# A change to a kernel

A Trainium2 kernel in raw Bass. Each change is traced through the code before it is run; then its result is given, and at the end why.

## The inputs

From the reference program:

~~~python
kernel_name = 'mk_perceiver_d1_seqx_r2_18a80c'
~~~

The reference program's inputs, by name, type and shape:

~~~text
x: float32 [4, 128, 512]
ctx_768: float32 [4, 2048, 384]
L0_xattn_Wq: float32 [512, 512]
L0_xattn_bq: float32 [512]
L0_xattn_Wk: float32 [384, 512]
L0_xattn_bk: float32 [512]
L0_xattn_Wv: float32 [384, 512]
L0_xattn_bv: float32 [512]
L0_attn_W_dq: float32 [512, 128]
L0_attn_W_uq: float32 [128, 512]
L0_attn_q_ln_g: float32 [128]
L0_attn_q_ln_b: float32 [128]
L0_attn_W_dkv: float32 [512, 128]
L0_attn_W_ukv: float32 [128, 1024]
L0_attn_kv_ln_g: float32 [128]
L0_attn_kv_ln_b: float32 [128]
L0_attn_W_o: float32 [512, 512]
L0_ffn_gate_w: float32 [16, 512]
L0_ffn_bias_e: float32 [16]
L0_ffn_up_w: float32 [16, 256, 512]
L0_ffn_down_w: float32 [16, 512, 256]
L0_ffn_shared_up: float32 [1024, 512]
L0_ffn_shared_down: float32 [512, 1024]
~~~

## The kernel

This version passes the check below. Parts that the changes do not touch are left out, as marked.

~~~python
from contextlib import ExitStack
import numpy as np
import concourse.bass as bass
from concourse import mybir
P = 128
F32 = mybir.dt.float32
F32R = mybir.dt.float32r
U8 = mybir.dt.uint8
ALU = mybir.AluOpType
ACT = mybir.ActivationFunctionType
AX = mybir.AxisListType
SHARED_BLOCKS = 4
def layer_program(nc, x, ctx_in, wq, wkT, wv, wd, wu, woT, experts, bq, bk, bv, gate, bias_e,
                  gammas_betas, out):
    NB, S, D = x.shape
    NKEY, TD = ctx_in.shape[1:]
    DC = D // P
    TC = TD // P
    CHUNK = 512
    KT = CHUNK // P
    NCH = NKEY // CHUNK
    G = NB * NCH
    HEADS = 16
    DH = D // HEADS
    ROWS = P // DH
    HT = HEADS // ROWS
    NX = experts.shape[0]
    NE = gate.shape[2]
    NSH = NX - NE
    IC = 2
    HALF = DC * IC * P
    T = NB * S
    GROUPS, PER, TOP_GROUPS, TOP_K, ROUTED_SCALE = 4, 4, 2, 4, 2.5
    EPS = 1e-5
    XSCALE = float(D) ** -0.5
    HSCALE = float(DH) ** -0.5
    RING = 8
    NW = 6
    W_Q, W_K, W_V, W_D, W_U, W_O = range(NW)
    assert S == P and HALF == IC * D and NE == GROUPS * PER and wd.shape[2] == 2 * P
    assert NB == 4 and HT == 4 and ROWS == 4 and NCH == KT == 4 and NSH == SHARED_BLOCKS
    with ExitStack() as es:
        def sb(name, shape, dt=F32):
            return es.enter_context(nc.sbuf_tensor(name, shape, dt))
        def sem(name):
            return es.enter_context(nc.semaphore(name))
        ident = sb("ident", [P, P])
        upper = sb("upper", [P, P])
        lowest = sb("lowest", [P, 1])
# ... lines 50 to 60 left out
        res = sb("res", [P, NB, D])
# ... lines 62 to 64 left out
        raw = sb("raw", [P, 2, 2 * HALF])
        UW = sb("UW", [P, 4 * HALF], F32R)
        DW = sb("DW", [P, 4 * HALF], F32R)
# ... lines 68 to 71 left out
        stats = sb("stats", [P, 3 * NB, 6])
# ... lines 73 to 86 left out
        hmax = sb("hmax", [P, NB, HEADS])
        hnb = sb("hnb", [P, NB, HEADS])
        hden = sb("hden", [P, NB, HEADS])
        hrd = sb("hrd", [P, NB, HEADS])
        wq_h, wq_l = UW[:, 0:2 * HALF], UW[:, 2 * HALF:4 * HALF]
        wk_h, wk_l = DW[:, 0:DC * TD], DW[:, DC * TD:2 * DC * TD]
        c_h = UW[:, 0:2 * T].rearrange("p (g t) -> p g t", g=2)
        c_l = UW[:, 2 * T:4 * T].rearrange("p (g t) -> p g t", g=2)
        oT_h, oT_l = DW[:, 0:TD], DW[:, TD:2 * TD]
        wd_h, wd_l = DW[:, 2 * HALF:3 * HALF], DW[:, 3 * HALF:4 * HALF]
# ... lines 97 to 99 left out
        RING_B, CT_B, QK_B, S_B, WT_B = RING * KT * TD * 4, 4 * TC * CHUNK * 4, 2 * TC * T * 4, 2 * NKEY * 4, 2 * CHUNK * 4
        sb("arena", [P, (RING_B + CT_B + QK_B + S_B + WT_B) // 4])
        ring_at = start
        ct_at = ring_at + RING_B
        qk_at = ct_at + CT_B
        s_at = qk_at + QK_B
        wt_at = s_at + S_B
        def at(name, shape, offset, dt=F32):
            return nc.alloc_sbuf_tensor_at(name, shape, dt, offset=offset)
# ... lines 109 to 117 left out
        wu_w = at("wu_w", [P, 2, 3 * D], qk_at, F32R)
        QT = at("QT", [P, HT, T], ring_at)
        KTr = at("KTr", [P, HT, T], ring_at + 8192)
        V = at("V", [P, NB, D], ring_at + 16384)
        hwT = at("hwT", [P, ROWS, HT * P], ring_at + 24576)
        masked_at = at("masked_at", [P, 2, HT * P], ring_at + 32768, U8)
        aT = at("aT", [P, 2, HT * P], ring_at + 34816, F32R)
        hw = at("hw", [P, 2, ROWS, HT * P], s_at)
# ... lines 126 to 147 left out
        cw_dram = nc.dram_tensor("cw_dram", (NE, T), F32, kind="Internal").ap()
        bank = [es.enter_context(nc.psum_tensor(f"bank{i}", [P, 512], F32)) for i in range(8)]
        x_in, small_in = sem("x_in"), sem("small_in")
# ... lines 151 to 153 left out
        w_hi, w_lo = sem("w_hi"), sem("w_lo")
        u_hi, u_lo, d_hi, d_lo = sem("u_hi"), sem("u_lo"), sem("d_hi"), sem("d_lo")
        var_ok, rstd_ok, xn_ok, xT_mm, xhi_ok, xlo_ok = (sem(n) for n in ("var_ok", "rstd_ok", "xn_ok", "xT_mm", "xhi_ok", "xlo_ok"))
# ... lines 157 to 161 left out
        oT_mm, oThi_ok, oTlo_ok, att_mm, down_mm, var2_ok, rstd2_ok, cqn_ok, cqT_mm, cf_ok, chi_ok, clo_ok = (sem(n) for n in (
            "oT_mm", "oThi_ok", "oTlo_ok", "att_mm", "down_mm", "var2_ok", "rstd2_ok", "cqn_ok", "cqT_mm", "cf_ok", "chi_ok", "clo_ok"))
        qkv_mm, qkv_act, qkv_dve, hs_mm, hnb_ok, exp_ok, hrd_ok, hw_ok, hwT_mm, hwT_ok, a_mm, ahi_ok, alo_ok, wo_mm = (sem(n) for n in (
            "qkv_mm", "qkv_act", "qkv_dve", "hs_mm", "hnb_ok", "exp_ok", "hrd_ok", "hw_ok", "hwT_mm", "hwT_ok", "a_mm", "ahi_ok", "alo_ok", "wo_mm"))
# ... lines 166 to 170 left out
        NSMALL = 7
        PAIRS = (NX - 2 - NSH) // 2
        def tok(b):
            return slice(b * S, (b + 1) * S)
        STEPS = G + 11
        def batch_at(step, first):
            b, r = divmod(step - first, NCH)
            return b if r == 0 and 0 <= b < NB else None
        block = es.enter_context(nc.Block())
        @block.sync
        def _(sp):
            sp.dma_start(res[:, 0:1, :], x[0:1].rearrange("b s d -> s b d")).then_inc(x_in, 16)
            sp.dma_start(raw[:, 0, :], wq[:, :, :].rearrange("p c n -> p (c n)")).then_inc(raw_in[0], 16)
            sp.dma_start(res[:, 1:NB, :], x[1:NB].rearrange("b s d -> s b d")).then_inc(x_in, 16)
            sp.dma_start(raw[:, 1, 0:DC * TD], wkT[:, :, :].rearrange("p c n -> p (c n)")).then_inc(raw_in[1], 16)
            sp.dma_start(bq_s[:], bq).then_inc(small_in, 16)
            sp.dma_start(bk_s[:], bk).then_inc(small_in, 16)
            sp.dma_start(bv_s[:], bv.partition_broadcast(P)).then_inc(small_in, 16)
            sp.dma_start(gate_s[:], gate).then_inc(small_in, 16)
            sp.dma_start(bias_s[:], bias_e.partition_broadcast(P)).then_inc(small_in, 16)
            for i in range(2):
                sp.dma_start(gb_s[:, i, :], gammas_betas[:, i, :]).then_inc(small_in, 16)
            def load_chunk(g):
                b, c = divmod(g, NCH)
                if g >= RING:
                    sp.wait_ge(o_mm, g - RING + 1)
                src = ctx_in[b, c * CHUNK:(c + 1) * CHUNK, :].rearrange("(p k) t -> p k t", k=KT)
                sp.dma_start(ring[:, g % RING], src).then_inc(ctx_at[g % RING], 16)
            def load_item(n, src, cols):
                sp.wait_ge(w_lo, n - 1)
                sp.dma_start(raw[:, n % 2, 0:cols], src.rearrange("p c n -> p (c n)")).then_inc(raw_in[n % 2], 16)
            for g in range(RING):
                load_chunk(g)
                if g == 3:
                    load_item(W_V, wv, TC * D)
                if g == 5:
                    load_item(W_D, wd, DC * 2 * P)
            load_item(W_U, wu, 3 * D)
            load_item(W_O, woT, DC * D)
            for g in range(RING, G):
                load_chunk(g)
            def load_expert(e, parity):
                sp.dma_start(raw[:, parity, :], experts[bass.ds(e, 1)].rearrange("e p n -> p (e n)")).then_inc(raw_in[parity], 16)
            sp.wait_ge(w_lo, NW - 1)
            load_expert(0, 0)
            sp.wait_ge(w_lo, NW)
            load_expert(1, 1)
            def load_next(e, parity):
                sp.wait_ge(u_lo, e + 1)
                sp.wait_ge(d_lo, e + 1)
                load_expert(e + 2, parity)
            for e in range(NSH):
                load_next(e, e % 2)
            sp.wait_ge(cwT_ok, 1)
            sp.dma_start(cw_dram, cwT[:, :]).then_inc(cw_out, 16)
            sp.wait_ge(cw_out, 16)
            for i in range(4):
                k = NE // 4
                sp.dma_start(cwb[:, i * k:(i + 1) * k, :], cw_dram[i * k:(i + 1) * k, :].partition_broadcast(P)).then_inc(cwb_in[i], 16)
            with sp.Fori(0, PAIRS) as i:
                for p in range(2):
                    load_next(i * 2 + NSH + p, p)
            for b in range(NB):
                sp.wait_ge(y_ok, b + 1)
                sp.dma_start(out[b], y[:, b, :]).then_inc(y_out, 16)
            sp.wait_ge(y_out, 16 * NB)
        @block.gpsimd
        def _(pool):
            nc.gpsimd.memset(ident[:], 0.0).then_inc(pool_link, 1)
            nc.gpsimd.memset(upper[:], 0.0).then_inc(pool_link, 1)
            nc.gpsimd.memset(earlier[:], 1.0).then_inc(pool_link, 1)
            nc.gpsimd.memset(lowest[:], -3.4e38).then_inc(consts, 1)
            nc.gpsimd.memset(mhalf[:], -0.5).then_inc(consts, 1)
            pool.wait_ge(pool_link, 3)
            nc.gpsimd.affine_select(out=ident[:], in_=ident[:], compare_op=ALU.not_equal, fill=1.0, base=0,
                                    pattern=[[-1, P]], channel_multiplier=1).then_inc(consts, 1)
            nc.gpsimd.affine_select(out=upper[:], in_=upper[:], compare_op=ALU.is_ge, fill=1.0, base=0,
                                    pattern=[[-1, P]], channel_multiplier=1).then_inc(consts, 1)
            nc.gpsimd.affine_select(out=earlier[:], in_=earlier[:], compare_op=ALU.is_gt, fill=0.0, base=0,
                                    pattern=[[1, NE], [-1, NE]], channel_multiplier=0).then_inc(consts, 1)
            pool.wait_ge(consts, 5)
            def inverse_root(n):
                pool.wait_ge(var_ok, n + 1)
                nc.gpsimd.tensor_tensor(rstd[:, n:n + 1], var[:, n:n + 1], mhalf[:, 0:1], ALU.pow).then_inc(rstd_ok, 1)
            for n in range(NB):
                inverse_root(n)
            for step in range(STEPS):
                if (b := batch_at(step, 11)) is not None:
                    inverse_root(NB + b)
                if (b := batch_at(step, 13)) is not None:
                    pool.wait_ge(var2_ok, b + 1)
                    nc.gpsimd.tensor_tensor(rstd2[:, b, :], var2[:, b, :], mhalf[:, 0:2], ALU.pow).then_inc(rstd2_ok, 1)
            for b in range(NB + 1):
                if b < NB:
                    for r in range(ROWS):
                        pool.wait_ge(hrd_ok, b * ROWS + r + 1)
                        w3 = hw[:, b % 2, r, :].rearrange("p (j k) -> p j k", j=HT)
                        rd = hrd[:, b, r * HT:(r + 1) * HT].unsqueeze(2).to_broadcast([P, HT, P])
                        nc.gpsimd.tensor_tensor(w3, w3, rd, ALU.mult).then_inc(hw_ok, 1)
                if b >= 1:
                    inverse_root(2 * NB + b - 1)
        @block.scalar
        def _(act_e):
            copy = nc.scalar.copy
            def item_hi(n, dst, cols):
                act_e.wait_ge(raw_in[n % 2], 16 * (n // 2 + 1))
                copy(dst, raw[:, n % 2, 0:cols]).then_inc(w_hi, 1)
            def up_hi(pair, p):
                act_e.wait_ge(raw_in[p], (pair + NW // 2 + 1) * 16)
                copy(u_w[p][0], raw[:, p, 0:HALF]).then_inc(u_hi, 1)
            def down_hi(e, p):
                copy(d_w[p][0], raw[:, p, HALF:2 * HALF]).then_inc(d_hi, 1)
            def rows_hi(n, src):
                act_e.wait_ge(xT_mm, n + 1)
                copy(xT_h[:, :, tok(n % NB)], src[:, :].rearrange("p (c t) -> p c t", c=DC)).then_inc(xhi_ok, 1)
# ... lines 286 to 297 left out
            for step in range(STEPS):
# ... lines 299 to 309 left out
                if step == 19:
                    act_e.wait_ge(s_mm, G)
                    item_hi(W_U, wu_w[:, 0, :], 3 * D)
                if step == 21:
                    item_hi(W_O, wo_w[:, 0, :], DC * D)
                if (b := batch_at(step, 14)) is not None:
                    act_e.wait_ge(cf_ok, b + 1)
                    copy(c_h[:, :, tok(b)], cf[:, :, :]).then_inc(chi_ok, 1)
                if (b := batch_at(step, 12)) is not None:
                    rows_hi(NB + b, bank[7])
# ... lines 320 to 326 left out
                if 0 <= g < G:
                    act_e.wait_ge(wT_mm, g + 1)
                    if g >= 2:
                        act_e.wait_ge(o_mm, g - 1)
                    copy(wT[:, g % 2, :], bank[5][:]).then_inc(wT_ok, 1)
                if (b := batch_at(step, 10)) is not None:
                    act_e.wait_ge(oT_mm, b + 1)
                    copy(oT_h, bank[7][:, 0:TD]).then_inc(oThi_ok, 1)
            def qkv_dst(n):
                return QT[:, n, :] if n < HT else KTr[:, n - HT, :] if n < 2 * HT else V[:, n - 2 * HT, :]
            for n in range(0, 2 * HT + NB, 2):
                act_e.wait_ge(qkv_mm, n + 1)
                copy(qkv_dst(n), bank[n % 6][:]).then_inc(qkv_act, 1)
            for b in range(NB + 2):
                for r in range(ROWS):
                    if b < NB:
                        act_e.wait_ge(hnb_ok, b * ROWS + r + 1)
                        for j in range(HT):
                            i = r * HT + j
                            e = nc.scalar.activation(hw[:, b % 2, r, j * P:(j + 1) * P], bank[r][:, j * P:(j + 1) * P],
                                                     ACT.Exp, bias=hnb[:, b, i:i + 1], scale=HSCALE,
                                                     accum_out=hden[:, b, i:i + 1])
                        e.then_inc(exp_ok, 1)
                    if 1 <= b <= NB:
                        act_e.wait_ge(hwT_mm, (b - 1) * ROWS + r + 1)
                        copy(hwT[:, r, :], bank[4 + r % 2][:]).then_inc(hwT_ok, 1)
                if b >= 2:
                    rows_hi(2 * NB + b - 2, bank[7])
                if 1 <= b <= NB:
                    act_e.wait_ge(a_mm, b)
                    copy(aT[:, 0, :], bank[6][:]).then_inc(ahi_ok, 1)
                if b in (2, 3):
                    up_hi(0, b % 2)
                    down_hi(b - 2, b % 2)
            act_e.wait_ge(lg_mm, 1)
            nc.scalar.activation(r_exp[:].rearrange("p b e -> p (b e)"), bank[0][:, 0:NB * NE], ACT.Exp, scale=-1.0).then_inc(rexp_ok, 1)
            def squares(e, p):
                for m in range(IC):
                    act_e.wait_ge(up_mm, IC * e + m + 1)
                    nc.scalar.activation(act[:, p, m, :], bank[4 + IC * p + m][:], ACT.Relu).then_inc(relu_ok, 1)
                    act_e.wait_ge(relu_ok, IC * e + m + 1)
                    nc.scalar.activation(act[:, p, m, :], act[:, p, m, :], ACT.Square).then_inc(sq_ok, 1)
# ... lines 369 to 386 left out
        def _(dve):
            V_ = nc.vector
            links = [0]
            def link(ins):
                links[0] += 1
                ins.then_inc(dve_link, 1)
                dve.wait_ge(dve_link, links[0])
            def f32(ap):
                return ap.bitcast(F32)
            def item_lo(n, hi, lo, cols):
                dve.wait_ge(w_hi, n + 1)
                V_.tensor_tensor(lo, raw[:, n % 2, 0:cols], f32(hi), ALU.subtract).then_inc(w_lo, 1)
            def up_lo(e, p):
                dve.wait_ge(u_hi, e + 1)
                V_.tensor_tensor(u_w[p][1], raw[:, p, 0:HALF], f32(u_w[p][0]), ALU.subtract).then_inc(u_lo, 1)
            def down_lo(e, p):
                dve.wait_ge(d_hi, e + 1)
                V_.tensor_tensor(d_w[p][1], raw[:, p, HALF:2 * HALF], f32(d_w[p][0]), ALU.subtract).then_inc(d_lo, 1)
            def norm(n):
                b = n % NB
                link(V_.bn_stats(stats[:, n, :], res[:, b, :]))
                link(V_.bn_aggr(mv[:, n, :], stats[:, n, :]))
                V_.tensor_scalar(var[:, n:n + 1], mv[:, n, 1:2], EPS, None, ALU.add).then_inc(var_ok, 1)
                if n >= 2:
                    dve.wait_ge(xT_mm, n - 1)
                dve.wait_ge(rstd_ok, n + 1)
                V_.tensor_scalar(xn[:, n % 2, :], res[:, b, :], mv[:, n, 0:1], rstd[:, n:n + 1],
                                 ALU.subtract, ALU.mult).then_inc(xn_ok, 1)
            def rows_lo(n, src):
                dve.wait_ge(xhi_ok, n + 1)
                V_.tensor_tensor(xT_l[:, :, tok(n % NB)], src[:, :].rearrange("p (c t) -> p c t", c=DC),
                                 f32(xT_h[:, :, tok(n % NB)]), ALU.subtract).then_inc(xlo_ok, 1)
            dve.wait_ge(x_in, 32)
            for b in range(NB):
                norm(b)
# ... lines 422 to 442 left out
            for step in range(STEPS):
# ... lines 444 to 453 left out
                if step == 19:
                    item_lo(W_U, wu_w[:, 0, :], wu_w[:, 1, :], 3 * D)
                if step == 21:
                    item_lo(W_O, wo_w[:, 0, :], wo_w[:, 1, :], DC * D)
                if (b := batch_at(step, 14)) is not None:
# ... lines 459 to 501 left out
                if (b := batch_at(step, 10)) is not None:
                    dve.wait_ge(oThi_ok, b + 1)
                    V_.tensor_tensor(oT_l, bank[7][:, 0:TD], f32(oT_h), ALU.subtract).then_inc(oTlo_ok, 1)
            def qkv_dst(n):
                return QT[:, n, :] if n < HT else KTr[:, n - HT, :] if n < 2 * HT else V[:, n - 2 * HT, :]
            for n in range(1, 2 * HT + NB, 2):
                dve.wait_ge(qkv_mm, n + 1)
                V_.tensor_copy(qkv_dst(n), bank[n % 6][:]).then_inc(qkv_dve, 1)
            def mask_and_max(b, r):
                i = b * ROWS + r
                s3 = bank[r][:].rearrange("p (j k) -> p j k", j=HT)
                out3 = masked_at[:, i % 2, :].rearrange("p (j k) -> p j k", j=HT)
                dve.wait_ge(hs_mm, i + 1)
                link(V_.scalar_tensor_tensor(out=out3, in0=s3, scalar=0.0, in1=upper[:].unsqueeze(1).to_broadcast([P, HT, P]),
                                             op0=ALU.is_equal, op1=ALU.max))
                link(V_.copy_predicated(bank[r][:], masked_at[:, i % 2, :], lowest[:, 0:1].to_broadcast([P, HT * P])))
                link(V_.tensor_reduce(out=hmax[:, b, r * HT:(r + 1) * HT], in_=s3, op=ALU.max, axis=AX.X))
                V_.tensor_scalar(hnb[:, b, r * HT:(r + 1) * HT], hmax[:, b, r * HT:(r + 1) * HT], -HSCALE, None,
                                 ALU.mult).then_inc(hnb_ok, 1)
            def inverse_sums(b, r):
                dve.wait_ge(exp_ok, b * ROWS + r + 1)
                V_.reciprocal(hrd[:, b, r * HT:(r + 1) * HT], hden[:, b, r * HT:(r + 1) * HT]).then_inc(hrd_ok, 1)
            for b in range(NB + 2):
                if b < NB:
                    mask_and_max(b, 0)
                    for r in range(1, ROWS):
                        mask_and_max(b, r)
                        inverse_sums(b, r - 1)
                    inverse_sums(b, ROWS - 1)
                if b >= 2:
                    rows_lo(2 * NB + b - 2, bank[7])
                if 1 <= b <= NB:
                    dve.wait_ge(ahi_ok, b)
                    V_.tensor_tensor(aT[:, 1, :], bank[6][:], f32(aT[:, 0, :]), ALU.subtract).then_inc(alo_ok, 1)
                    dve.wait_ge(wo_mm, b)
                    link(V_.tensor_tensor(res[:, b - 1, :], bank[7][:], res[:, b - 1, :], ALU.add))
                    norm(2 * NB + b - 1)
                if b in (2, 3):
                    up_lo(b - 2, b % 2)
                    down_lo(b - 2, b % 2)
            def flat(t):
                return t[:].rearrange("p b e -> p (b e)")
            def ranks(dst, c1, c2, v, n):
                mine = v[:].unsqueeze(3).to_broadcast([P, NB, n, n])
                other = v[:].unsqueeze(2).to_broadcast([P, NB, n, n])
                V_.tensor_tensor(c1[:], other, mine, ALU.is_gt)
                link(V_.tensor_tensor(c2[:], other, mine, ALU.is_equal))
                link(V_.tensor_tensor(c2[:], c2[:], earlier[:, 0:n, 0:n].unsqueeze(1).to_broadcast([P, NB, n, n]), ALU.mult))
                link(V_.tensor_tensor(c1[:], c1[:], c2[:], ALU.add))
                link(V_.tensor_reduce(out=dst[:], in_=c1[:], op=ALU.add, axis=AX.X))
# ... lines 552 to 573 left out
            def gated(e, p, routed):
                for m in range(IC):
                    k = IC * e + m + 1
                    dve.wait_ge(sq_ok, k)
                    a = act[:, p, m, :]
                    if routed:
                        V_.tensor_tensor(a, a, cwb[:, bass.ds(e - NSH, 1), :].rearrange("p e t -> p (e t)"), ALU.mult).then_inc(weighted, 1)
                        dve.wait_ge(weighted, k - IC * NSH)
                    V_.tensor_copy(gh[:, p, m, :], a).then_inc(ghi_ok, 1)
                    dve.wait_ge(ghi_ok, k)
                    V_.tensor_tensor(gl[:, p, m, :], a, f32(gh[:, p, m, :]), ALU.subtract).then_inc(g_ok, 1)
# ... lines 585 to 613 left out
        def _(pe):
            mm = nc.tensor.matmul
            def split_mm(dst, a, b, start, stop):
                mm(dst, a[0], b[1], start=start, stop=False)
                mm(dst, a[0], b[0], start=False, stop=False)
                return mm(dst, a[1], b[0], start=False, stop=stop)
            def rows_T(n, dst):
                pe.wait_ge(xn_ok, n + 1)
                for c in range(DC):
                    last = nc.tensor.transpose(dst[:, c * P:(c + 1) * P], xn[:, n % 2, c * P:(c + 1) * P], ident[:])
                last.then_inc(xT_mm, 1)
# ... lines 625 to 722 left out
            pe.wait_ge(clo_ok, NB)
            pe.wait_ge(w_lo, W_U + 1)
            for n in range(2 * HT + NB):
                if n >= 6:
                    pe.wait_ge(qkv_dve if n % 2 else qkv_act, (n - 6) // 2 + 1)
                if n < 2 * HT:
                    i, o = n // HT, n * P
                    last = split_mm(bank[n % 6][:], (wu_w[:, 0, o:o + P], wu_w[:, 1, o:o + P]), (c_h[:, i, :], c_l[:, i, :]), True, True)
                else:
                    b = n - 2 * HT
                    last = split_mm(bank[n % 6][:], (c_h[:, 1, tok(b)], c_l[:, 1, tok(b)]),
                                    (wu_w[:, 0, 2 * D:3 * D], wu_w[:, 1, 2 * D:3 * D]), True, True)
                last.then_inc(qkv_mm, 1)
            pe.wait_ge(qkv_act, HT + NB // 2)
            pe.wait_ge(qkv_dve, HT + NB // 2)
            def attend(b, r):
                pe.wait_ge(hwT_ok, b * ROWS + r + 1)
                if r == 0 and b >= 1:
                    pe.wait_ge(alo_ok, b)
                rows = slice(r * DH, (r + 1) * DH)
                for j in range(HT):
                    h = j * ROWS + r
                    last = mm(bank[6][rows, j * P:(j + 1) * P], V[:, b, h * DH:(h + 1) * DH], hwT[:, r, j * P:(j + 1) * P],
                              start=True, stop=True)
                return last
            for b in range(NB + 2):
                if b < NB:
                    for r in range(ROWS):
                        rows = slice(r * DH, (r + 1) * DH)
                        if b >= 1:
                            pe.wait_ge(exp_ok, (b - 1) * ROWS + r + 1)
                        for j in range(HT):
                            last = mm(bank[r][:, j * P:(j + 1) * P], QT[rows, j, tok(b)], KTr[rows, j, tok(b)], start=True, stop=True)
                        last.then_inc(hs_mm, 1)
                if b >= 2:
                    rows_T(2 * NB + b - 2, bank[7])
                if 1 <= b <= NB:
                    a = b - 1
                    for r in range(ROWS):
                        i = a * ROWS + r
                        pe.wait_ge(hw_ok, i + 1)
                        if i >= 2:
                            pe.wait_ge(hwT_ok, i - 1)
                        for j in range(HT):
                            last = nc.tensor.transpose(bank[4 + r % 2][:, j * P:(j + 1) * P], hw[:, a % 2, r, j * P:(j + 1) * P], ident[:])
                        last.then_inc(hwT_mm, 1)
                        if r >= 1:
                            attend(a, r - 1)
                    attend(a, ROWS - 1).then_inc(a_mm, 1)
                    pe.wait_ge(w_lo, W_O + 1)
                    pe.wait_ge(alo_ok, a + 1)
                    if a >= 1:
                        pe.wait_ge(xlo_ok, 2 * NB + a)
                    for j in range(HT):
                        last = split_mm(bank[7][:], (aT[:, 0, j * P:(j + 1) * P], aT[:, 1, j * P:(j + 1) * P]),
                                        (wo_w[:, 0, j * D:(j + 1) * D], wo_w[:, 1, j * D:(j + 1) * D]), j == 0, j == HT - 1)
                    last.then_inc(wo_mm, 1)
            pe.wait_ge(xlo_ok, 3 * NB)
            for b in range(NB):
# ... lines 782 to 785 left out
            def up(e, p, first=False):
                pe.wait_ge(u_lo, e + 1)
                for m in range(IC):
                    if not first:
                        pe.wait_ge(relu_ok, IC * (e - 2) + m + 1)
                    for c in range(DC):
                        o = c * IC * P + m * P
                        last = split_mm(bank[4 + IC * p + m][:], (u_w[p][0][:, o:o + P], u_w[p][1][:, o:o + P]),
                                        (xT_h[:, c, :], xT_l[:, c, :]), c == 0, c == DC - 1)
                    last.then_inc(up_mm, 1)
# ... lines 796 to 832 left out
def kernel(**inputs):
# ... lines 834 to 836 left out
    D = a["x"].shape[2]
    def rows(w):
        return w.reshape(-1, P, w.shape[1]).transpose(1, 0, 2)
# ... lines 840 to 868 left out
    aps = [nc.dram_tensor(f"in_{k}", v.shape, mybir.dt.from_np(v.dtype), kind="ExternalInput").ap() for k, v in arrays.items()]
    out = nc.dram_tensor("out_y", a["x"].shape, F32, kind="ExternalOutput").ap()
# ... lines 871 to 874 left out
~~~

## The check

Each version is built for the chip and then run in the instruction-level simulator with its race detector on. The run must end, and the outputs must be finite and agree with the reference within bounds. A version can fail by a data race, a semaphore race, a deadlock, NaN or inf, wrong values, a read of memory that it has not written, or a refusal by the build. The simulator fills memory that was never written with NaN and refuses most reads of bytes that still belong to an earlier tile. The race detector takes semaphore waits and drains, with what follows from them, as order. Queue order serves between TensorE's matmuls and transposes, except in the row-tile case below; on another engine it does not order a compute instruction's write after an earlier compute instruction's read, whatever the distance. It also counts as data races, when nothing orders them, two engines on one PSUM bank and 32-partition quadrant, reads included; two matmuls from different row tiles of one tiling mode into one bank and quadrant; and two Pool instructions in which different Q7 cores both read or both write the same 16 partitions, the cores being counted from each operand's start partition. A wait on an engine's compute instruction covers its earlier compute instructions. Most reads of SBUF or PSUM bytes last written under another tensor's name are refused, padding included.

## Change 1, to the kernel above

~~~diff
--- before.py
+++ after.py
@@ -93,6 +93,8 @@
         c_h = UW[:, 0:2 * T].rearrange("p (g t) -> p g t", g=2)
         c_l = UW[:, 2 * T:4 * T].rearrange("p (g t) -> p g t", g=2)
         oT_h, oT_l = DW[:, 0:TD], DW[:, TD:2 * TD]
+        wuq = [DW[:, 2 * TD + i * D:2 * TD + (i + 1) * D] for i in range(2)]
+        wukv = [UW[:, 2 * HALF + i * 2 * D:2 * HALF + (i + 1) * 2 * D] for i in range(2)]
         wd_h, wd_l = DW[:, 2 * HALF:3 * HALF], DW[:, 3 * HALF:4 * HALF]
         u_w = [[UW[:, (2 * p + i) * HALF:(2 * p + i + 1) * HALF] for i in range(2)] for p in range(2)]
         d_w = [[DW[:, (2 * p + i) * HALF:(2 * p + i + 1) * HALF] for i in range(2)] for p in range(2)]
@@ -115,14 +117,11 @@
         sc = at("sc", [P, 2, NKEY], s_at)
         wT = at("wT", [P, 2, CHUNK], wt_at)
         wo_w = at("wo_w", [P, 2, DC * D], ct_at, F32R)
-        wu_w = at("wu_w", [P, 2, 3 * D], qk_at, F32R)
-        QT = at("QT", [P, HT, T], ring_at)
-        KTr = at("KTr", [P, HT, T], ring_at + 8192)
-        V = at("V", [P, NB, D], ring_at + 16384)
-        hwT = at("hwT", [P, ROWS, HT * P], ring_at + 24576)
-        masked_at = at("masked_at", [P, 2, HT * P], ring_at + 32768, U8)
-        aT = at("aT", [P, 2, HT * P], ring_at + 34816, F32R)
-        hw = at("hw", [P, 2, ROWS, HT * P], s_at)
+        qkv = at("qkv", [P, 2, 3, D], ring_at)
+        hwT = at("hwT", [P, 2, HT * P], qk_at)
+        aT = at("aT", [P, 2, HT * P], qk_at + 4096, F32R)
+        masked_at = at("masked_at", [P, 2, HT * P], qk_at + 8192, U8)
+        hw = at("hw", [P, ROWS, HT * P], s_at)
         cwb = at("cwb", [P, NE, T], ring_at)
         act = at("act", [P, 2, IC, T], ring_at + 32768)
         gh = at("gh", [P, 2, IC, T], ct_at, F32R)
@@ -147,7 +146,7 @@
         r_c2 = at("r_c2", [P, NB, NE, NE], s_at + 4096)
         cw_dram = nc.dram_tensor("cw_dram", (NE, T), F32, kind="Internal").ap()
         bank = [es.enter_context(nc.psum_tensor(f"bank{i}", [P, 512], F32)) for i in range(8)]
-        x_in, small_in = sem("x_in"), sem("small_in")
+        x_in, small_in = [sem(f"x_in{b}") for b in range(NB)], sem("small_in")
         raw_in = [sem("raw_in0"), sem("raw_in1")]
         ctx_at = [sem(f"ctx_in{i}") for i in range(RING)]
         consts = sem("consts")
@@ -161,8 +160,8 @@
             "cT_mm", "cThi_ok", "cTlo_ok", "s_mm", "s_ok", "xnb_ok", "w_ok", "wT_mm", "wT_ok", "o_mm", "o_ok"))
         oT_mm, oThi_ok, oTlo_ok, att_mm, down_mm, var2_ok, rstd2_ok, cqn_ok, cqT_mm, cf_ok, chi_ok, clo_ok = (sem(n) for n in (
             "oT_mm", "oThi_ok", "oTlo_ok", "att_mm", "down_mm", "var2_ok", "rstd2_ok", "cqn_ok", "cqT_mm", "cf_ok", "chi_ok", "clo_ok"))
-        qkv_mm, qkv_act, qkv_dve, hs_mm, hnb_ok, exp_ok, hrd_ok, hw_ok, hwT_mm, hwT_ok, a_mm, ahi_ok, alo_ok, wo_mm = (sem(n) for n in (
-            "qkv_mm", "qkv_act", "qkv_dve", "hs_mm", "hnb_ok", "exp_ok", "hrd_ok", "hw_ok", "hwT_mm", "hwT_ok", "a_mm", "ahi_ok", "alo_ok", "wo_mm"))
+        qkv_mm, qkv_ok, hs_mm, hnb_ok, exp_ok, hrd_ok, hw_ok, hwT_mm, hwT_ok, a_mm, ahi_ok, alo_ok, wo_mm = (sem(n) for n in (
+            "qkv_mm", "qkv_ok", "hs_mm", "hnb_ok", "exp_ok", "hrd_ok", "hw_ok", "hwT_mm", "hwT_ok", "a_mm", "ahi_ok", "alo_ok", "wo_mm"))
         lg_mm, rexp_ok, cw_ok, cwT_mm, cwT_ok, cw_out = (sem(n) for n in ("lg_mm", "rexp_ok", "cw_ok", "cwT_mm", "cwT_ok", "cw_out"))
         cwb_in = [sem(f"cwb_in{i}") for i in range(4)]
         up_mm, relu_ok, sq_ok, g_ok, acc_mm, y_mm, y_ok, y_out = (sem(n) for n in (
@@ -172,16 +171,27 @@
         PAIRS = (NX - 2 - NSH) // 2
         def tok(b):
             return slice(b * S, (b + 1) * S)
-        STEPS = G + 11
+        Q_STEP = G
+        U_STEP = Q_STEP + 2
+        UNITS = NB * ROWS
+        STEPS = U_STEP + UNITS + 5
         def batch_at(step, first):
             b, r = divmod(step - first, NCH)
             return b if r == 0 and 0 <= b < NB else None
+        def unit_at(step, lag):
+            u = step - U_STEP - lag
+            return u if 0 <= u < UNITS else None
+        def experts_first(step, up, down):
+            if step >= STEPS - 4:
+                e, half = divmod(step - (STEPS - 4), 2)
+                (down if half else up)(e)
+        WO_STEP = U_STEP + ROWS - 1 + 4
         block = es.enter_context(nc.Block())
         @block.sync
         def _(sp):
-            sp.dma_start(res[:, 0:1, :], x[0:1].rearrange("b s d -> s b d")).then_inc(x_in, 16)
+            for b in range(NB):
+                sp.dma_start(res[:, b, :], x[b]).then_inc(x_in[b], 16)
             sp.dma_start(raw[:, 0, :], wq[:, :, :].rearrange("p c n -> p (c n)")).then_inc(raw_in[0], 16)
-            sp.dma_start(res[:, 1:NB, :], x[1:NB].rearrange("b s d -> s b d")).then_inc(x_in, 16)
             sp.dma_start(raw[:, 1, 0:DC * TD], wkT[:, :, :].rearrange("p c n -> p (c n)")).then_inc(raw_in[1], 16)
             sp.dma_start(bq_s[:], bq).then_inc(small_in, 16)
             sp.dma_start(bk_s[:], bk).then_inc(small_in, 16)
@@ -260,20 +270,21 @@
                 if (b := batch_at(step, 13)) is not None:
                     pool.wait_ge(var2_ok, b + 1)
                     nc.gpsimd.tensor_tensor(rstd2[:, b, :], var2[:, b, :], mhalf[:, 0:2], ALU.pow).then_inc(rstd2_ok, 1)
-            for b in range(NB + 1):
-                if b < NB:
-                    for r in range(ROWS):
-                        pool.wait_ge(hrd_ok, b * ROWS + r + 1)
-                        w3 = hw[:, b % 2, r, :].rearrange("p (j k) -> p j k", j=HT)
-                        rd = hrd[:, b, r * HT:(r + 1) * HT].unsqueeze(2).to_broadcast([P, HT, P])
-                        nc.gpsimd.tensor_tensor(w3, w3, rd, ALU.mult).then_inc(hw_ok, 1)
-                if b >= 1:
-                    inverse_root(2 * NB + b - 1)
+                if (u := unit_at(step, 0)) is not None:
+                    b, r = divmod(u, ROWS)
+                    pool.wait_ge(hrd_ok, u + 1)
+                    w3 = hw[:, r, :].rearrange("p (j k) -> p j k", j=HT)
+                    rd = hrd[:, b, r * HT:(r + 1) * HT].unsqueeze(2).to_broadcast([P, HT, P])
+                    nc.gpsimd.tensor_tensor(w3, w3, rd, ALU.mult).then_inc(hw_ok, 1)
+                if (b := batch_at(step, WO_STEP)) is not None:
+                    inverse_root(2 * NB + b)
         @block.scalar
         def _(act_e):
             copy = nc.scalar.copy
             def item_hi(n, dst, cols):
                 act_e.wait_ge(raw_in[n % 2], 16 * (n // 2 + 1))
+                if n == W_U:
+                    copy(wukv[0], raw[:, n % 2, D:3 * D])
                 copy(dst, raw[:, n % 2, 0:cols]).then_inc(w_hi, 1)
             def up_hi(pair, p):
                 act_e.wait_ge(raw_in[p], (pair + NW // 2 + 1) * 16)
@@ -307,11 +318,12 @@
                     item_hi(W_V, wv_w[:, 0, :], TC * D)
                 if step == 2:
                     item_hi(W_D, wd_h, HALF)
-                if step == 19:
+                if step == 4:
+                    item_hi(W_U, wuq[0], D)
+                if step == G + 1:
                     act_e.wait_ge(s_mm, G)
-                    item_hi(W_U, wu_w[:, 0, :], 3 * D)
-                if step == 21:
                     item_hi(W_O, wo_w[:, 0, :], DC * D)
+                experts_first(step, lambda e: up_hi(0, e), lambda e: down_hi(e, e))
                 if (b := batch_at(step, 14)) is not None:
                     act_e.wait_ge(cf_ok, b + 1)
                     copy(c_h[:, :, tok(b)], cf[:, :, :]).then_inc(chi_ok, 1)
@@ -332,32 +344,31 @@
                 if (b := batch_at(step, 10)) is not None:
                     act_e.wait_ge(oT_mm, b + 1)
                     copy(oT_h, bank[7][:, 0:TD]).then_inc(oThi_ok, 1)
-            def qkv_dst(n):
-                return QT[:, n, :] if n < HT else KTr[:, n - HT, :] if n < 2 * HT else V[:, n - 2 * HT, :]
-            for n in range(0, 2 * HT + NB, 2):
-                act_e.wait_ge(qkv_mm, n + 1)
-                copy(qkv_dst(n), bank[n % 6][:]).then_inc(qkv_act, 1)
-            for b in range(NB + 2):
-                for r in range(ROWS):
-                    if b < NB:
-                        act_e.wait_ge(hnb_ok, b * ROWS + r + 1)
-                        for j in range(HT):
-                            i = r * HT + j
-                            e = nc.scalar.activation(hw[:, b % 2, r, j * P:(j + 1) * P], bank[r][:, j * P:(j + 1) * P],
-                                                     ACT.Exp, bias=hnb[:, b, i:i + 1], scale=HSCALE,
-                                                     accum_out=hden[:, b, i:i + 1])
-                        e.then_inc(exp_ok, 1)
-                    if 1 <= b <= NB:
-                        act_e.wait_ge(hwT_mm, (b - 1) * ROWS + r + 1)
-                        copy(hwT[:, r, :], bank[4 + r % 2][:]).then_inc(hwT_ok, 1)
-                if b >= 2:
-                    rows_hi(2 * NB + b - 2, bank[7])
-                if 1 <= b <= NB:
-                    act_e.wait_ge(a_mm, b)
-                    copy(aT[:, 0, :], bank[6][:]).then_inc(ahi_ok, 1)
-                if b in (2, 3):
-                    up_hi(0, b % 2)
-                    down_hi(b - 2, b % 2)
+                if (b := batch_at(step, WO_STEP)) is not None:
+                    act_e.wait_ge(a_mm, ROWS * (b + 1))
+                    copy(aT[:, 0, :], bank[4][:]).then_inc(ahi_ok, 1)
+                for i in range(3):
+                    if (b := batch_at(step, Q_STEP + i)) is not None:
+                        act_e.wait_ge(qkv_mm, 3 * b + i + 1)
+                        copy(qkv[:, b % 2, i, :], bank[2][:]).then_inc(qkv_ok, 1)
+                if (u := unit_at(step, 2)) is not None:
+                    act_e.wait_ge(hwT_mm, u + 1)
+                    if u >= 2:
+                        act_e.wait_ge(a_mm, u - 1)
+                    copy(hwT[:, u % 2, :], bank[3][:]).then_inc(hwT_ok, 1)
+                if (u := unit_at(step, 0)) is not None:
+                    b, r = divmod(u, ROWS)
+                    act_e.wait_ge(hnb_ok, u + 1)
+                    if u >= ROWS:
+                        act_e.wait_ge(hwT_mm, u - ROWS + 1)
+                    for j in range(HT):
+                        i = r * HT + j
+                        e = nc.scalar.activation(hw[:, r, j * P:(j + 1) * P], bank[u % 2][:, j * P:(j + 1) * P],
+                                                 ACT.Exp, bias=hnb[:, b, i:i + 1], scale=HSCALE,
+                                                 accum_out=hden[:, b, i:i + 1])
+                    e.then_inc(exp_ok, 1)
+                if (b := batch_at(step, WO_STEP + 1)) is not None:
+                    rows_hi(2 * NB + b, bank[6])
             act_e.wait_ge(lg_mm, 1)
             nc.scalar.activation(r_exp[:].rearrange("p b e -> p (b e)"), bank[0][:, 0:NB * NE], ACT.Exp, scale=-1.0).then_inc(rexp_ok, 1)
             def squares(e, p):
@@ -395,6 +406,8 @@
                 return ap.bitcast(F32)
             def item_lo(n, hi, lo, cols):
                 dve.wait_ge(w_hi, n + 1)
+                if n == W_U:
+                    V_.tensor_tensor(wukv[1], raw[:, n % 2, D:3 * D], f32(wukv[0]), ALU.subtract)
                 V_.tensor_tensor(lo, raw[:, n % 2, 0:cols], f32(hi), ALU.subtract).then_inc(w_lo, 1)
             def up_lo(e, p):
                 dve.wait_ge(u_hi, e + 1)
@@ -402,23 +415,44 @@
             def down_lo(e, p):
                 dve.wait_ge(d_hi, e + 1)
                 V_.tensor_tensor(d_w[p][1], raw[:, p, HALF:2 * HALF], f32(d_w[p][0]), ALU.subtract).then_inc(d_lo, 1)
-            def norm(n):
-                b = n % NB
-                link(V_.bn_stats(stats[:, n, :], res[:, b, :]))
+            def moments(n):
+                link(V_.bn_stats(stats[:, n, :], res[:, n % NB, :]))
                 link(V_.bn_aggr(mv[:, n, :], stats[:, n, :]))
                 V_.tensor_scalar(var[:, n:n + 1], mv[:, n, 1:2], EPS, None, ALU.add).then_inc(var_ok, 1)
+            def normalise(n):
+                b = n % NB
                 if n >= 2:
                     dve.wait_ge(xT_mm, n - 1)
                 dve.wait_ge(rstd_ok, n + 1)
                 V_.tensor_scalar(xn[:, n % 2, :], res[:, b, :], mv[:, n, 0:1], rstd[:, n:n + 1],
                                  ALU.subtract, ALU.mult).then_inc(xn_ok, 1)
+            def norm(n):
+                moments(n)
+                normalise(n)
             def rows_lo(n, src):
                 dve.wait_ge(xhi_ok, n + 1)
                 V_.tensor_tensor(xT_l[:, :, tok(n % NB)], src[:, :].rearrange("p (c t) -> p c t", c=DC),
                                  f32(xT_h[:, :, tok(n % NB)]), ALU.subtract).then_inc(xlo_ok, 1)
-            dve.wait_ge(x_in, 32)
-            for b in range(NB):
-                norm(b)
+            def mask_and_max(u):
+                b, r = divmod(u, ROWS)
+                s3 = bank[u % 2][:].rearrange("p (j k) -> p j k", j=HT)
+                out3 = masked_at[:, u % 2, :].rearrange("p (j k) -> p j k", j=HT)
+                dve.wait_ge(hs_mm, u + 1)
+                link(V_.scalar_tensor_tensor(out=out3, in0=s3, scalar=0.0, in1=upper[:].unsqueeze(1).to_broadcast([P, HT, P]),
+                                             op0=ALU.is_equal, op1=ALU.max))
+                link(V_.copy_predicated(bank[u % 2][:], masked_at[:, u % 2, :], lowest[:, 0:1].to_broadcast([P, HT * P])))
+                link(V_.tensor_reduce(out=hmax[:, b, r * HT:(r + 1) * HT], in_=s3, op=ALU.max, axis=AX.X))
+                V_.tensor_scalar(hnb[:, b, r * HT:(r + 1) * HT], hmax[:, b, r * HT:(r + 1) * HT], -HSCALE, None,
+                                 ALU.mult).then_inc(hnb_ok, 1)
+            def inverse_sums(u):
+                b, r = divmod(u, ROWS)
+                dve.wait_ge(exp_ok, u + 1)
+                V_.reciprocal(hrd[:, b, r * HT:(r + 1) * HT], hden[:, b, r * HT:(r + 1) * HT]).then_inc(hrd_ok, 1)
+            for b in range(NB):
+                dve.wait_ge(x_in[b], 16)
+                moments(b)
+            for b in range(NB):
+                normalise(b)
             item_lo(W_Q, wq_h, wq_l, 2 * HALF)
             item_lo(W_K, wk_h, wk_l, DC * TD)
             for b in range(NB):
@@ -451,10 +485,11 @@
                     item_lo(W_V, wv_w[:, 0, :], wv_w[:, 1, :], TC * D)
                 if step == 2:
                     item_lo(W_D, wd_h, wd_l, HALF)
-                if step == 19:
-                    item_lo(W_U, wu_w[:, 0, :], wu_w[:, 1, :], 3 * D)
-                if step == 21:
+                if step == 4:
+                    item_lo(W_U, wuq[0], wuq[1], D)
+                if step == G + 1:
                     item_lo(W_O, wo_w[:, 0, :], wo_w[:, 1, :], DC * D)
+                experts_first(step, lambda e: up_lo(e, e), lambda e: down_lo(e, e))
                 if (b := batch_at(step, 14)) is not None:
                     dve.wait_ge(cqT_mm, b + 1)
                     for i in range(2):
@@ -502,43 +537,19 @@
                 if (b := batch_at(step, 10)) is not None:
                     dve.wait_ge(oThi_ok, b + 1)
                     V_.tensor_tensor(oT_l, bank[7][:, 0:TD], f32(oT_h), ALU.subtract).then_inc(oTlo_ok, 1)
-            def qkv_dst(n):
-                return QT[:, n, :] if n < HT else KTr[:, n - HT, :] if n < 2 * HT else V[:, n - 2 * HT, :]
-            for n in range(1, 2 * HT + NB, 2):
-                dve.wait_ge(qkv_mm, n + 1)
-                V_.tensor_copy(qkv_dst(n), bank[n % 6][:]).then_inc(qkv_dve, 1)
-            def mask_and_max(b, r):
-                i = b * ROWS + r
-                s3 = bank[r][:].rearrange("p (j k) -> p j k", j=HT)
-                out3 = masked_at[:, i % 2, :].rearrange("p (j k) -> p j k", j=HT)
-                dve.wait_ge(hs_mm, i + 1)
-                link(V_.scalar_tensor_tensor(out=out3, in0=s3, scalar=0.0, in1=upper[:].unsqueeze(1).to_broadcast([P, HT, P]),
-                                             op0=ALU.is_equal, op1=ALU.max))
-                link(V_.copy_predicated(bank[r][:], masked_at[:, i % 2, :], lowest[:, 0:1].to_broadcast([P, HT * P])))
-                link(V_.tensor_reduce(out=hmax[:, b, r * HT:(r + 1) * HT], in_=s3, op=ALU.max, axis=AX.X))
-                V_.tensor_scalar(hnb[:, b, r * HT:(r + 1) * HT], hmax[:, b, r * HT:(r + 1) * HT], -HSCALE, None,
-                                 ALU.mult).then_inc(hnb_ok, 1)
-            def inverse_sums(b, r):
-                dve.wait_ge(exp_ok, b * ROWS + r + 1)
-                V_.reciprocal(hrd[:, b, r * HT:(r + 1) * HT], hden[:, b, r * HT:(r + 1) * HT]).then_inc(hrd_ok, 1)
-            for b in range(NB + 2):
-                if b < NB:
-                    mask_and_max(b, 0)
-                    for r in range(1, ROWS):
-                        mask_and_max(b, r)
-                        inverse_sums(b, r - 1)
-                    inverse_sums(b, ROWS - 1)
-                if b >= 2:
-                    rows_lo(2 * NB + b - 2, bank[7])
-                if 1 <= b <= NB:
-                    dve.wait_ge(ahi_ok, b)
-                    V_.tensor_tensor(aT[:, 1, :], bank[6][:], f32(aT[:, 0, :]), ALU.subtract).then_inc(alo_ok, 1)
-                    dve.wait_ge(wo_mm, b)
-                    link(V_.tensor_tensor(res[:, b - 1, :], bank[7][:], res[:, b - 1, :], ALU.add))
-                    norm(2 * NB + b - 1)
-                if b in (2, 3):
-                    up_lo(b - 2, b % 2)
-                    down_lo(b - 2, b % 2)
+                if (b := batch_at(step, WO_STEP)) is not None:
+                    dve.wait_ge(ahi_ok, b + 1)
+                    V_.tensor_tensor(aT[:, 1, :], bank[4][:], f32(aT[:, 0, :]), ALU.subtract).then_inc(alo_ok, 1)
+                if (u := unit_at(step, 0)) is not None:
+                    mask_and_max(u)
+                if (u := unit_at(step, 0)) is not None:
+                    inverse_sums(u)
+                if (b := batch_at(step, WO_STEP)) is not None:
+                    dve.wait_ge(wo_mm, b + 1)
+                    link(V_.tensor_tensor(res[:, b, :], bank[5][:], res[:, b, :], ALU.add))
+                    norm(2 * NB + b)
+                if (b := batch_at(step, WO_STEP + 1)) is not None:
+                    rows_lo(2 * NB + b, bank[6])
             def flat(t):
                 return t[:].rearrange("p b e -> p (b e)")
             def ranks(dst, c1, c2, v, n):
@@ -720,63 +731,60 @@
                     for t in range(TC):
                         last = nc.tensor.transpose(bank[7][:, t * P:(t + 1) * P], onorm[:, t * P:(t + 1) * P], ident[:])
                     last.then_inc(oT_mm, 1)
-            pe.wait_ge(clo_ok, NB)
-            pe.wait_ge(w_lo, W_U + 1)
-            for n in range(2 * HT + NB):
-                if n >= 6:
-                    pe.wait_ge(qkv_dve if n % 2 else qkv_act, (n - 6) // 2 + 1)
-                if n < 2 * HT:
-                    i, o = n // HT, n * P
-                    last = split_mm(bank[n % 6][:], (wu_w[:, 0, o:o + P], wu_w[:, 1, o:o + P]), (c_h[:, i, :], c_l[:, i, :]), True, True)
-                else:
-                    b = n - 2 * HT
-                    last = split_mm(bank[n % 6][:], (c_h[:, 1, tok(b)], c_l[:, 1, tok(b)]),
-                                    (wu_w[:, 0, 2 * D:3 * D], wu_w[:, 1, 2 * D:3 * D]), True, True)
-                last.then_inc(qkv_mm, 1)
-            pe.wait_ge(qkv_act, HT + NB // 2)
-            pe.wait_ge(qkv_dve, HT + NB // 2)
-            def attend(b, r):
-                pe.wait_ge(hwT_ok, b * ROWS + r + 1)
-                if r == 0 and b >= 1:
-                    pe.wait_ge(alo_ok, b)
-                rows = slice(r * DH, (r + 1) * DH)
-                for j in range(HT):
-                    h = j * ROWS + r
-                    last = mm(bank[6][rows, j * P:(j + 1) * P], V[:, b, h * DH:(h + 1) * DH], hwT[:, r, j * P:(j + 1) * P],
-                              start=True, stop=True)
-                return last
-            for b in range(NB + 2):
-                if b < NB:
-                    for r in range(ROWS):
-                        rows = slice(r * DH, (r + 1) * DH)
-                        if b >= 1:
-                            pe.wait_ge(exp_ok, (b - 1) * ROWS + r + 1)
-                        for j in range(HT):
-                            last = mm(bank[r][:, j * P:(j + 1) * P], QT[rows, j, tok(b)], KTr[rows, j, tok(b)], start=True, stop=True)
-                        last.then_inc(hs_mm, 1)
-                if b >= 2:
-                    rows_T(2 * NB + b - 2, bank[7])
-                if 1 <= b <= NB:
-                    a = b - 1
-                    for r in range(ROWS):
-                        i = a * ROWS + r
-                        pe.wait_ge(hw_ok, i + 1)
-                        if i >= 2:
-                            pe.wait_ge(hwT_ok, i - 1)
-                        for j in range(HT):
-                            last = nc.tensor.transpose(bank[4 + r % 2][:, j * P:(j + 1) * P], hw[:, a % 2, r, j * P:(j + 1) * P], ident[:])
-                        last.then_inc(hwT_mm, 1)
-                        if r >= 1:
-                            attend(a, r - 1)
-                    attend(a, ROWS - 1).then_inc(a_mm, 1)
+                for i in range(3):
+                    if (b := batch_at(step, Q_STEP + i)) is None:
+                        continue
+                    pe.wait_ge(clo_ok, b + 1)
+                    pe.wait_ge(w_lo, W_U + 1)
+                    if b + i > 0:
+                        pe.wait_ge(qkv_ok, 3 * b + i)
+                    for j in range(HT):
+                        if i == 2:
+                            last = split_mm(bank[2][:], (c_h[:, 1, tok(b)], c_l[:, 1, tok(b)]),
+                                            (wukv[0][:, D:2 * D], wukv[1][:, D:2 * D]), True, True)
+                            break
+                        w = (wuq, wukv)[i]
+                        last = split_mm(bank[2][:, j * P:(j + 1) * P], (w[0][:, j * P:(j + 1) * P], w[1][:, j * P:(j + 1) * P]),
+                                        (c_h[:, i, tok(b)], c_l[:, i, tok(b)]), True, True)
+                    last.then_inc(qkv_mm, 1)
+                if (u := unit_at(step, 0)) is not None:
+                    b, r = divmod(u, ROWS)
+                    rows = slice(r * DH, (r + 1) * DH)
+                    pe.wait_ge(qkv_ok, 3 * b + 2)
+                    if u >= 2:
+                        pe.wait_ge(exp_ok, u - 1)
+                    for j in range(HT):
+                        o = slice(j * P, (j + 1) * P)
+                        last = mm(bank[u % 2][:, o], qkv[rows, b % 2, 0, o], qkv[rows, b % 2, 1, o], start=True, stop=True)
+                    last.then_inc(hs_mm, 1)
+                if (u := unit_at(step, 3)) is not None:
+                    b, r = divmod(u, ROWS)
+                    rows = slice(r * DH, (r + 1) * DH)
+                    pe.wait_ge(hwT_ok, u + 1)
+                    pe.wait_ge(qkv_ok, 3 * b + 3)
+                    if r == 0 and b >= 1:
+                        pe.wait_ge(alo_ok, b)
+                    for j in range(HT):
+                        h = j * ROWS + r
+                        last = mm(bank[4][rows, j * P:(j + 1) * P], qkv[:, b % 2, 2, h * DH:(h + 1) * DH],
+                                  hwT[:, u % 2, j * P:(j + 1) * P], start=True, stop=True)
+                    last.then_inc(a_mm, 1)
+                if (u := unit_at(step, 2)) is not None:
+                    pe.wait_ge(hw_ok, u + 1)
+                    if u >= 1:
+                        pe.wait_ge(hwT_ok, u)
+                    for j in range(HT):
+                        last = nc.tensor.transpose(bank[3][:, j * P:(j + 1) * P], hw[:, u % ROWS, j * P:(j + 1) * P], ident[:])
+                    last.then_inc(hwT_mm, 1)
+                if (b := batch_at(step, WO_STEP)) is not None:
                     pe.wait_ge(w_lo, W_O + 1)
-                    pe.wait_ge(alo_ok, a + 1)
-                    if a >= 1:
-                        pe.wait_ge(xlo_ok, 2 * NB + a)
+                    pe.wait_ge(alo_ok, b + 1)
                     for j in range(HT):
-                        last = split_mm(bank[7][:], (aT[:, 0, j * P:(j + 1) * P], aT[:, 1, j * P:(j + 1) * P]),
+                        last = split_mm(bank[5][:], (aT[:, 0, j * P:(j + 1) * P], aT[:, 1, j * P:(j + 1) * P]),
                                         (wo_w[:, 0, j * D:(j + 1) * D], wo_w[:, 1, j * D:(j + 1) * D]), j == 0, j == HT - 1)
                     last.then_inc(wo_mm, 1)
+                if (b := batch_at(step, WO_STEP + 1)) is not None:
+                    rows_T(2 * NB + b, bank[6])
             pe.wait_ge(xlo_ok, 3 * NB)
             for b in range(NB):
                 for c in range(DC):
~~~

### Trace

1. The hunks in order.
 - `wuq` and `wukv` become views of DW and UW.
 - The arena is relaid: `qkv` at ring_at; `hwT`, `aT`, `masked_at` at qk_at; a single-batch `hw` at s_at. `wu_w`, `QT`, `KTr`, `V` go.
 - `x_in` becomes four semaphores. `qkv_act`/`qkv_dve` become `qkv_ok`.
 - Step constants become Q_STEP=16, U_STEP=18, UNITS=16, STEPS=39, WO_STEP=25. The x loads go per batch.
 - Pool, ACT, DVE and PE move self-attention into the step loop, on banks 0-1 (scores), 2 (qkv), 3 (transposes), 4 (attend), 5 (output projection), 6 (rows).
 - W_U moves to step 4, W_O to step 17, the first experts to steps 35-38. `norm` splits in two.

2. Sizes. HALF=1024 and D=T=512. The old `act` at ring_at+32768 (8192 B) lay below `gh` at ct_at, so RING_B is at least 40960, which gives TC at least 3. A raw half holds DC*TD, at most 2048, so TD is 384 or 512. QK_B is then at least 12288. New `masked_at` ends at 8192+1024=9216, which fits. `qkv` takes 12288 B of the ring.

3. DW and UW views. For TD=512 `oT` is DW 0:1024, `wuq` 1024:2048, `wd` 2048:4096; for TD=384 `wuq` is 768:1792. They are disjoint. `c_h`/`c_l` fill UW 0:2048 and `wukv` fills 2048:4096. Does step 4 overwrite wk or wq while PE reads them? Step 2 already put `wd_h` over part of wk in the passing version, and PE's reading lines are left out, so no fault is printed here.

4. W_U contents. `wukv[0]` copies raw D:3D, K then V; `(wuq, wukv)[i]` picks Q at i=0 and K at i=1, and `wukv[..][:, D:2 * D]` is V. The c index is 0 for Q and 1 for K and V, as before. The unsignalled ACT copy precedes the one with `w_hi`, and the unsignalled DVE subtract precedes `w_lo`, so the later waits cover both.

5. Loads. W_U waits w_lo>=3, and raw_in[0] reaches 48, which `16 * (n // 2 + 1)` asks. W_O waits w_lo>=4, given by W_D at step 2. Chunks 8 and on follow, as before. Experts 0 and 1 bring 64, matching `pair + NW // 2 + 1`. The counts agree.

6. x and norm. Each `x_in[b]` gets one DMA and a wait of 16. The four `moments` raise var_ok to 4; Pool answers in order. `normalise(2)` waits xT_mm>=1, which PE raises from xn 0. `mv` was ordered by its `link`. Closed.

7. Can ACT overwrite live ring data at step 16? `qkv` b=0 lies in ring slot 0 (6144 B), last filled by chunk 8; b=1 reaches slot 1 at most, chunk 9. oT of batch b is at step 4b+10, so o_mm of chunk g is by about step g+7: 15 and 16 for these. ACT writes them after qkv_mm of steps 16 and 20, behind those matmuls on PE. The exact lag is left out.

8. Reuse of `qkv[:, b % 2]`. Q for b=2 is written at step 24; Q for b=0 was last read by u=3 at step 21. V for b=2 is written at step 26; V for b=0 was last read by attend u=3 at step 24. The qkv_mm wait is on a later PE instruction in each case. Bank 2 is reused after `pe.wait_ge(qkv_ok, 3 * b + i)`. Reads wait 3b+2 for Q and K and 3b+3 for V: at b=1, 5 and 6, the right counts.

9. Scores. Unit u uses bank u%2 and waits exp_ok>=u-1, so unit u-2 is through exp, and through DVE by hnb_ok. Successive row tiles in one bank are thereby separated. Unit 15 waits 14.

10. `hw` has four slots. u=4 waits hwT_mm>=1, u=15 waits 12: the transpose of u-4 is done, and it had waited hw_ok, so Pool is done too. First writes at steps 18-21 cover 8192 B, the first half of `sc` if halves alternate by batch, so batch 2's. hnb_ok depends on hs_mm, which follows PE's transposes of batch 2 by the lag of step 7. Lines placing those transposes are left out.

11. `masked_at` and `hwT` over the qk region: hs_mm for u=0 needs qkv_ok>=2, and the second copy is ACT's at step 17, after `act_e.wait_ge(s_mm, G)`. All score matmuls are thus finished.

12. Transposes and attend. Bank 3 waits hwT_ok>=u. `hwT` slot u%2 waits a_mm>=u-1. Bank 4 takes four column tiles, all from row tile 0; r=0 of the next batch waits alo_ok>=b, after both readers.

13. Output. ACT rewrites `aT` at step 29 after a_mm>=8, behind wo of step 25 on PE. Bank 5 at step 29 waits alo_ok>=2, which covers DVE's add at step 25. Does bank 6 lack the removed xlo wait? rows_T(9) waits xn_ok>=10; DVE's normalise(9) at step 29 comes after rows_lo(8) at step 26, which waited on ACT. That order closes it.

14. Deadlock at step 25. ACT copies `aT` on a_mm>=4 (step 24); DVE raises alo_ok before its mask. PE attend u=4 needs hwT_ok>=5 (ACT step 24) and alo_ok>=1, then transposes u=5 with hw_ok>=6. ACT's hwT copy follows, then exp u=7, whose hnb_ok DVE gives; `inverse_sums` follows; Pool's unit 7 precedes inverse_root(8); DVE takes wo_mm and norm(8). xT_mm>=7 was reached by step 24. No cycle. At step 18 only V0 and u=0 join. The last trip, step 38, runs rows 11 on all three engines.

15. Step 17's ACT wait for s_mm 16 sits before the rest of that step; `sc` must be whole before batch 3's later work, so scores of chunk 15 fall by step 16 or 17. Whether one needs a later ACT line of step 17 is left out.

16. Experts. `u_w[0]` at step 35 covers c, last read at step 30; ACT waited qkv_mm>=12 there. `d_w[0]` at step 36 covers `wuq`, last read at step 28. `xlo_ok` 12 gates logits and covers the readers of banks 0-6.

17. Banks 0-4 start at steps 16-21 while the hidden pipeline may still use some banks; those lines are left out. The start steps are staggered (2 at 16, 0-1 at 18, 3 at 20, 4 at 21).

18. No fault stands in the printed lines. The riskiest new access is rows_T into bank 6 without an explicit xlo wait, closed by `pe.wait_ge(xn_ok, n + 1)`. The forecast is a pass, with a bank conflict against unseen lines as the main remaining risk.

Verdict before the run: it passes the check (chance of passing: 72 in 100).

### Result

The version passed the check.

## Why change 1 passed

A near version deadlocked:

~~~text
DeadlockException: Deadlock detected!
simulate(): machine quiescent with 39 timeline(s) still parked — deadlock:
  core 0 I-1285: parked on SemWait { wait: SyncWait { sync_type: semaphore, id: 164, ant_name: Some("exp_ok"), wait_mode: sem_ge_imm, wait_value: Some(8), wait_reg: None }, receive_overhead_ns: 7 }
  core 0 I-138: parked on SemWait { wait: SyncWait { sync_type: semaphore, id: 119, ant_name: Some("u_lo"), wait_mode: sem_ge_imm, wait_value: Some(1), wait_reg: None }, receive_overhead_ns: 0 }
[cut]
~~~

From that version to this one:

~~~diff
--- before.py
+++ after.py
@@ -345,4 +345,7 @@
                     act_e.wait_ge(oT_mm, b + 1)
                     copy(oT_h, bank[7][:, 0:TD]).then_inc(oThi_ok, 1)
+                if (b := batch_at(step, WO_STEP)) is not None:
+                    act_e.wait_ge(a_mm, ROWS * (b + 1))
+                    copy(aT[:, 0, :], bank[4][:]).then_inc(ahi_ok, 1)
                 for i in range(3):
                     if (b := batch_at(step, Q_STEP + i)) is not None:
@@ -365,7 +368,4 @@
                                                  accum_out=hden[:, b, i:i + 1])
                     e.then_inc(exp_ok, 1)
-                if (b := batch_at(step, WO_STEP)) is not None:
-                    act_e.wait_ge(a_mm, ROWS * (b + 1))
-                    copy(aT[:, 0, :], bank[4][:]).then_inc(ahi_ok, 1)
                 if (b := batch_at(step, WO_STEP + 1)) is not None:
                     rows_hi(2 * NB + b, bank[6])
@@ -538,4 +538,7 @@
                     dve.wait_ge(oThi_ok, b + 1)
                     V_.tensor_tensor(oT_l, bank[7][:, 0:TD], f32(oT_h), ALU.subtract).then_inc(oTlo_ok, 1)
+                if (b := batch_at(step, WO_STEP)) is not None:
+                    dve.wait_ge(ahi_ok, b + 1)
+                    V_.tensor_tensor(aT[:, 1, :], bank[4][:], f32(aT[:, 0, :]), ALU.subtract).then_inc(alo_ok, 1)
                 if (u := unit_at(step, 0)) is not None:
                     mask_and_max(u)
@@ -543,6 +546,4 @@
                     inverse_sums(u)
                 if (b := batch_at(step, WO_STEP)) is not None:
-                    dve.wait_ge(ahi_ok, b + 1)
-                    V_.tensor_tensor(aT[:, 1, :], bank[4][:], f32(aT[:, 0, :]), ALU.subtract).then_inc(alo_ok, 1)
                     dve.wait_ge(wo_mm, b + 1)
                     link(V_.tensor_tensor(res[:, b, :], bank[5][:], res[:, b, :], ALU.add))
~~~

The easiest place to break is step 25, WO_STEP, where the output side of batch 0 meets unit 7. PE comes to attend unit 4 (r=0, b=1) and runs `pe.wait_ge(alo_ok, b)`; only after that does it transpose unit 5 and raise hwT_mm to 6. ACT needs that 6 for its hwT copy of unit 5, which stands before exp of unit 7. So alo_ok must reach 1 without needing exp 7.

Here it does. ACT runs `copy(aT[:, 0, :], bank[4][:])` before that hwT copy and needs only a_mm 4, from step 24. DVE subtracts into `aT[:, 1, :]` before `mask_and_max(u)` and `inverse_sums(u)`.

The near version had ACT's copy after exp and DVE's subtract after `inverse_sums(u)`. Then DVE waited for exp_ok 8, ACT for hwT_mm 6, and PE for alo_ok 1, which DVE had not reached: a ring. The message prints exp_ok with value 8, which is unit 7's `dve.wait_ge(exp_ok, u + 1)`. The other two waits are not in the printed part, so they are likely, from the code. By the code both moves are needed, since DVE's subtract waits for ahi_ok; moving one alone was not run. The rule is in the code: each engine's waits block what follows them in its stream.

On a chip. No chip run of this version is shown, and a pass in the simulator leaves that open.

The trace in hindsight. The forecast was right. Step 14 decided it: it walked step 25 with a_mm 4, alo_ok 1, hwT_ok 5 and hw_ok 6, and set DVE's alo_ok before the mask, which is the order the near version lacked. The closing step named rows_T into bank 6 as riskiest; the near run shows that alo_ok was the tighter place. One false detail, step 17: "0-1 at 18". Bank 1 starts with unit 1 at step 19; only bank 0 starts at 18. Steps 3, 7, 10, 15 and 17 rested partly on left-out lines. The pass settles those doubts for the simulator: wk and wq reuse, the ring and `sc` lag, s_mm at step 17, and shared banks.

To carry over. When stages of several batches are merged into one step loop, follow each semaphore wait within one step across all engines, and check that the handoff a later PE wait needs (here alo_ok) is issued before any wait that depends on that PE work.
